# A change to a kernel

A Trainium2 kernel in Tile for eight cores. Each change is traced through the code before it is run; then its result is given, and at the end why.

## The inputs

From the reference program:

~~~python
kernel_name = 'mk_hybrid_d1_jaxref_r4_96247f'
~~~

The reference program's inputs, by name, type and shape, before any split over the cores:

~~~text
L0_attn_a_x: bfloat16 [16, 512, 256]
L0_attn_a_ln_gamma: bfloat16 [256]
L0_attn_a_ln_beta: bfloat16 [256]
L0_attn_a_Wq: bfloat16 [256, 256]
L0_attn_a_bq: bfloat16 [256]
L0_attn_a_Wk: bfloat16 [256, 256]
L0_attn_a_bk: bfloat16 [256]
L0_attn_a_Wv: bfloat16 [256, 256]
L0_attn_a_bv: bfloat16 [256]
L0_attn_a_Wo: bfloat16 [256, 256]
L0_attn_a_bo: bfloat16 [256]
L0_attn_b_Wq: bfloat16 [256, 256]
L0_attn_b_bq: bfloat16 [256]
L0_attn_b_Wk: bfloat16 [256, 256]
L0_attn_b_bk: bfloat16 [256]
L0_attn_b_Wv: bfloat16 [256, 256]
L0_attn_b_bv: bfloat16 [256]
L0_attn_b_Wo: bfloat16 [256, 256]
L0_attn_b_bo: bfloat16 [256]
L0_attn_b_pos_bias: bfloat16 [16, 1023]
L0_ffn_w_gate: bfloat16 [704, 256]
L0_ffn_w_up: bfloat16 [704, 256]
L0_ffn_w_down: bfloat16 [256, 704]
~~~

## The kernel

This version passes the check below. Parts that the changes do not touch are left out, as marked.

~~~python
import numpy as np
import ml_dtypes
import concourse.bass as bass
import concourse.tile as tile
from concourse import mybir
F32 = mybir.dt.float32
BF = mybir.dt.bfloat16
FP16 = mybir.dt.float16
U16 = mybir.dt.uint16
AF = mybir.ActivationFunctionType
ALU = mybir.AluOpType
AX = mybir.AxisListType
PSUM = bass.MemoryType.PSUM
D = 256
L = 512
# ... lines 16 to 18 left out
EPS = 1e-5
NEG = -1.0e9
PFX_A = "L0_attn_a_"
PFX_B = "L0_attn_b_"
# ... lines 23 to 26 left out
def _bf(a):
    return np.asarray(a, np.float32).astype(ml_dtypes.bfloat16)
def _consts():
    c = {}
    c["ident"] = _bf(np.eye(128))
    j64 = np.zeros((128, 64))
    for p in range(128):
        j64[p, 63 - p % 64] = 1.0
    c["j64"] = _bf(j64)
    neg = np.zeros((128, 2, 128))
    i64 = np.zeros((128, 64))
    for p in range(128):
        i64[p, p % 64] = 1.0
        for cc in range(2):
            neg[p, cc, : 64 * cc + p % 64] = NEG
    c["negm"] = _bf(neg.reshape(128, 256))
    c["i64"] = _bf(i64)
    dsel = np.zeros((128, 2, 4, 32))
    sel = np.zeros((128, 4, 2, 128))
    for q in range(4):
        for r in range(4):
            for cc in range(2):
                dsel[32 * r + 16, cc, q, cc * 16 + 4 * q + r] = 1.0
                sel[cc * 16 + 4 * q + r, q, cc, 32 * r : 32 * r + 16] = 1.0
    c["dsel"] = _bf(dsel.reshape(128, 256))
    c["sel"] = _bf(sel.reshape(128, 8 * 128))
    blk = np.zeros((128, 128))
    for p in range(128):
# ... lines 55 to 61 stand in the diff
    rope = np.concatenate([np.cos(fr).T[m], np.sin(fr).T[m]], axis=1).astype(np.float32)
# ... lines 63 to 87 stand in the diff
    nc = k.nc
# ... lines 89 to 175 stand in the diff
                nc.gpsimd.tensor_copy(
                    tp[:, o, :].rearrange("p (h e) -> p h e", e=32)[:, :, 0:16], t[:, o, :].rearrange("p (h e) -> p h e", e=16)
# ... lines 178 to 184 stand in the diff
            nk = 2
        pad = n in ("Wq", "Wk")
# ... lines 187 to 196 stand in the diff
                    wt[:, kk, :].rearrange("p (h e) -> p h e", e=32)[:, :, 0:16], ps[:, kk, :].rearrange("p (h e) -> p h e", e=16)
                )
# ... lines 199 to 229 stand in the diff
    v = nc.vector
    ab = sp.tile([P, C, N], BF, name="qab" + nm)
    v.tensor_scalar(ab[:].bitcast(U16), src[:].bitcast(U16), 0x7FFF, None, ALU.bitwise_and)
    sc = sp.tile([P, C, nb], F32, name="qsc" + nm)
    v.tensor_reduce(sc[:], ab[:].rearrange("p c (b t) -> p c b t", t=16), AX.X, ALU.max)
    v.tensor_scalar(sc[:], sc[:], 1.0 / 6.0, 1e-12, ALU.mult, ALU.max)
    rs = sp.tile([P, C, nb], F32, name="qrs" + nm)
    v.reciprocal(rs[:], sc[:])
    v.tensor_scalar(rs[:], rs[:], 2.0**-14, None, ALU.mult)
    v.tensor_scalar(sc[:], sc[:], 2.0**14, None, ALU.mult)
    xs = sp.tile([P, C, N], FP16, name="qxs" + nm)
    out = sp.tile([P, C, N], BF, name="qout" + nm)
    for c in range(C):
        v.tensor_tensor(
            xs[:, c, :].rearrange("p (b t) -> p b t", t=16),
            src[:, c, :].rearrange("p (b t) -> p b t", t=16),
            rs[:, c, :].unsqueeze(2).to_broadcast([P, nb, 16]),
            ALU.mult,
        )
    q = ab[:].bitcast(U16)
    v.tensor_scalar(q, xs[:].bitcast(U16), -0.25, 1.0 / 512.0, ALU.add, ALU.mult)
    v.tensor_scalar(xs[:].bitcast(U16), q, 512.0, None, ALU.mult)
    for c in range(C):
        v.tensor_tensor(
            out[:, c, :].rearrange("p (t b) -> p b t", t=16),
            xs[:, c, :].rearrange("p (b t) -> p b t", t=16),
            sc[:, c, :].unsqueeze(2).to_broadcast([P, nb, 16]),
            ALU.mult,
        )
    return out
def load_ffn(k, ins):
    nc, sp = k.nc, k.prep
    pid = nc.sync.partition_id()
    k.rawgu = sp.tile([88, 2, D], BF, name="raw_gu")
    for w, n in enumerate(("gate", "up")):
        src = ins["L0_ffn_w_" + n][:, :].rearrange("(b c tt) f -> c tt b f", c=8, tt=2)
        for tt in range(2):
            nc.sync.dma_start(out=k.rawgu[tt * 44 : (tt + 1) * 44, w, :], in_=src[bass.ds(pid, 1), tt])
    k.rawd = sp.tile([32, 1, FF], BF, name="raw_d")
    src = ins["L0_ffn_w_down"][:, :].rearrange("(b c tt) f -> c tt b f", c=8, tt=2)
    for tt in range(2):
        nc.sync.dma_start(out=k.rawd[tt * 16 : (tt + 1) * 16, 0, :], in_=src[bass.ds(pid, 1), tt])
def prep_ffn(k):
    nc, cp, sp = k.nc, k.const, k.prep
# ... lines 274 to 282 stand in the diff
            o = w * 176 + kk * 88
            nc.tensor.transpose(ps[:, o : o + 88], qgu[:, w, kk * 128 : (kk + 1) * 128], k.ident[0:88, 0:88])
    for c in range(6):
        n = 128 if c < 5 else 64
# ... lines 287 to 296 stand in the diff
        inc = cc.remote_dma_broadcast_einops(k.wall[:], mine[:], remote_sem=recv, repeat="R p f -> S p R f")
        cc.wait_inc(recv, inc, acquire=[k.wall[:]])
def w_gu(k, w, kk, n0):
    o = w * 176 + kk * 88
    return k.wall[:, n0 // 88 : n0 // 88 + 4, o : o + 88]
def w_down(k, c, n):
    return k.wall[0:n, :, 352 + 32 * c : 384 + 32 * c]
# ... lines 304 to 316 stand in the diff
def transpose_in(k, src, xt, n0, eng):
    nc = k.nc
    n = src.shape[1]
# ... lines 320 to 326 stand in the diff
    else:
        nc.vector.tensor_copy(dst, ps[:])
def proj(k, xt, w, ch, name):
    nc = k.nc
    ps = mm_tile(k, [128, L], F32, name)
    for kk in range(2):
        nc.tensor.matmul(ps[:], lhsT=w[:, kk, ch * 128 : (ch + 1) * 128], rhs=xt[:, kk, :], start=kk == 0, stop=kk == 1)
    return ps
def proj_v(k, xt, wv, bv, vp):
    nc = k.nc
    for j in range(0, 4, 2):
        ps = mm_tile(k, [128, 2, D], F32, "pv")
        for jj in range(2):
            for kk in range(2):
                nc.tensor.matmul(
                    ps[:, jj, :],
                    lhsT=xt[:, kk, (j + jj) * 128 : (j + jj + 1) * 128],
                    rhs=wv[:, kk, :],
                    start=kk == 0,
# ... lines 346 to 348 left out
        nc.vector.tensor_copy(
            vp[:, j : j + 2, :].rearrange("p j (h e) -> p j h e", e=32)[:, :, :, 0:16],
            ps[:].rearrange("p j (h e) -> p j h e", e=16),
        )
def qk_a(k, st):
    nc = k.nc
    xt = st.xt
    q = k.work.tile([128, 2, L], BF, name="qA", tag="q")
    kt = k.work.tile([128, 4, 2, L], BF, name="kA", tag="k")
    kv = [kt[:, p] for p in range(4)]
    for ch in range(2):
        for i, n in enumerate(("Wq", "Wk")):
            p0 = proj(k, xt, k.wA[n], ch, "p0")
            t1 = k.work.tile([128, L], F32, name="rt1", tag="rt1")
            nc.vector.scalar_tensor_tensor(t1[:], p0[:], k.bA[:, 4 * i + ch : 4 * i + ch + 1], k.cosT, ALU.add, ALU.mult)
            p1 = proj(k, xt, k.wA[n + "r"], ch, "p1")
            t2 = k.work.tile([128, L], F32, name="rt2", tag="rt2")
            nc.vector.scalar_tensor_tensor(t2[:], p1[:], k.bA[:, 4 * i + 2 + ch : 4 * i + 3 + ch], k.sinT, ALU.add, ALU.mult)
            if n == "Wq":
                nc.gpsimd.tensor_tensor(q[:, ch, :], t1[:], t2[:], ALU.add)
            else:
                kr = k.work.tile([128, L], BF, name="kr", tag="kr")
# ... lines 371 to 377 stand in the diff
    xt = st.xt
    q = k.work.tile([128, 4, L], BF, name="qB", tag="q")
    kt = k.work.tile([128, 2, 4, L], BF, name="kB", tag="k")
    for c in range(4):
        p0 = mm_tile(k, [128, L], F32, "p0")
        for kk in range(2):
            nc.tensor.matmul(
                p0[:], lhsT=k.wB["Wq"][:, kk, c * 128 : (c + 1) * 128], rhs=xt[:, kk, :], start=kk == 0, stop=False, skip_group_check=True
# ... lines 386 to 399 stand in the diff
    nc = k.nc
    q0 = ih * HL
    if kind == "A":
        kc, qc = st.kv[2 * quad + p][:, ch], st.q[:, ch]
    else:
        kc, qc = st.kv[p][:, 2 * ch + quad], st.q[:, 2 * ch + quad]
    for c in range(2):
        for x in range(2):
            rows = slice(64 * x, 64 * x + 64)
            nc.tensor.matmul(
                s[64 * c : 64 * c + 64, x, i0:HL],
                lhsT=kc[rows, jb * 128 + 64 * c : jb * 128 + 64 * c + 64],
                rhs=qc[rows, q0 + i0 : q0 + HL],
                start=True,
                stop=kind == "A" and jb // 2 != ih,
                tile_position=(64 * x, 64 * c),
            )
    if kind == "A" and jb // 2 != ih:
        return
    for c in range(2):
        for x in range(2):
            rows = slice(64 * x, 64 * x + 64)
# ... lines 422 to 429 left out
def attention(k, kind, st, vp, ih):
# ... lines 431 to 433 left out
    def pv(o, pt, ch, jb, i0):
        for quad in range(2):
            for r in range(4):
                h = ch * 8 + (4 * (r // 2) + 2 * quad + r % 2 if kind == "A" else 4 * quad + r)
                nc.tensor.matmul(
                    o[32 * r : 32 * r + 32, quad, i0:HL],
                    lhsT=vp[:, jb, 32 * h : 32 * h + 32],
                    rhs=pt[:, 4 * quad + r, i0:HL],
                    start=(jb == 0 and quad == 0),
                    stop=(jb == nj - 1 and quad == 1),
                    tile_position=(0, 32 * r),
                    skip_group_check=True,
                )
        if jb == nj - 1:
            nc.scalar.copy(ob[:, 2 * ch : 2 * ch + 2, :], o[:])
            if ch == 1:
                st.done[ih] = ob
    for ch in range(2):
        o = k.po.tile([128, 2, HL], F32, name="o")
        for jb in range(nj):
            i0 = max(0, jb * 128 - ih * HL) if kind == "A" else 0
            pt = k.ppool.tile([128, 8, HL], BF, name="pt")
            for quad in range(2):
                for p in range(2):
# ... lines 458 to 464 stand in the diff
                    k.pvq.append(lambda o=o, pt=pt, c=ch, j=jb, z=i0: pv(o, pt, c, j, z))
                yield
# ... lines 467 to 474 stand in the diff
    for c in range(2):
        for q in range(4):
            nc.tensor.matmul(den[:], lhsT=k.dsel[:, c, q, :], rhs=ob[:, q, c * 128 : (c + 1) * 128], start=n == 0, stop=n == 7)
            n += 1
# ... lines 479 to 484 stand in the diff
        for q in range(2):
            for c in range(2):
                nc.tensor.matmul(
# ... lines 488 to 500 stand in the diff
            nc.tensor.matmul(ps[:, i, :], lhsT=on[:, q, i * 128 : (i + 1) * 128], rhs=wo[:, q, :], start=q == 0, stop=False)
        nc.tensor.matmul(ps[:, i, :], lhsT=k.ones[0:1, 0:128], rhs=bo[:], start=False, stop=True)
# ... lines 503 to 533 stand in the diff
    st.res = k.resid.tile([128, 4, D], F32, name="resA", tag="r")
    for i in range(4):
        g.tensor_scalar(
            st.res[:, i, :].rearrange("p (t b) -> p t b", t=16),
            xin[:, i, :].rearrange("p (b t) -> p t b", t=16),
            r1[:, i : i + 1],
            nm[:, i : i + 1],
            ALU.mult,
            ALU.add,
        )
# ... lines 544 to 563 stand in the diff
    qp = k.qpool
    ab = qp.tile([128, n, width], BF, name="ab" + nm)
    nc.vector.tensor_scalar(ab[:].bitcast(U16), src[:].bitcast(U16), 0x7FFF, None, ALU.bitwise_and)
    wdt = width
    while wdt > nb:
        hf = wdt // 2
        nc.vector.tensor_tensor(ab[:, :, 0:hf], ab[:, :, 0:hf], ab[:, :, hf:wdt], ALU.max)
        wdt = hf
    sc = qp.tile([128, n, nb], F32, name="sc" + nm)
    nc.vector.tensor_scalar(sc[:], ab[:, :, 0:nb], post / 6.0, 1e-12, ALU.mult, ALU.max)
    rs = qp.tile([128, n, nb], F32, name="rs" + nm)
    nc.vector.reciprocal(rs[:], sc[:])
    rsb = qp.tile([128, n, nb], BF, name="rsb" + nm)
    nc.vector.tensor_scalar(rsb[:], rs[:], post * 2.0**-14, None, ALU.mult)
    scb = qp.tile([128, n, nb], BF, name="scb" + nm)
    nc.vector.tensor_scalar(scb[:], sc[:], 2.0**14, None, ALU.mult)
    xs = src[:].bitcast(FP16)
    def v4(t):
        return t.rearrange("p n (t b) -> p n t b", t=16)
    def bc(t):
        return t[:].unsqueeze(2).to_broadcast([128, n, 16, nb])
# ... lines 585 to 607 stand in the diff
            if tail:
                g = k.ps.tile([128, 2, L], F32, name="s")[:, 0, 0:352]
            else:
                g = mm_tile(k, [128, 352], F32, "g")[:, :]
            u = mm_tile(k, [128, 352], F32, "u")[:, :]
            for w, ps in ((0, g), (1, u)):
                for kk in range(2):
                    nc.tensor.matmul(
                        ps, lhsT=xt[:, kk, ii * 128 : (ii + 1) * 128], rhs=w_gu(k, w, kk, n0), start=kk == 0, stop=kk == 1
                    )
            if tail:
                sg = k.work.tile([128, 352], BF, name="sgt", tag="sg")
                nc.scalar.activation(sg[:], g, AF.Silu)
            else:
                th = k.work.tile([128, 352], F32, name="th", tag="th")
                nc.scalar.activation(th[:], g, AF.Tanh, scale=0.5)
# ... lines 624 to 669 stand in the diff
    k.tc, k.nc = tc, nc
    x = ins["L0_attn_a_x"]
# ... lines 672 to 678 stand in the diff
        tc.tile_pool(name="qpool", bufs=2) as k.qpool,
        tc.tile_pool(name="ps", bufs=2, space=PSUM) as k.ps,
        tc.tile_pool(name="po", bufs=1, space=PSUM) as k.po,
# ... lines 682 to 709 stand in the diff
        def epi_b(b, ih):
            if ih == 0:
                stage(b, "x3")
            yield from epilogue(k, st[b], ih, k.wB["Wo"], k.boB, st[b].x2, st[b].x3)
        def ffn1(b, ih):
            if ih == 0:
                stage(b, "x2")
# ... lines 717 to 723 stand in the diff
                    d[:].rearrange("p (t b) -> p t b", t=16),
# ... lines 725 to 749 stand in the diff
        mine = obf[:, a:b, :].rearrange("p i f -> p (i f)")
        return cc.remote_dma_broadcast_einops(every[n][:, :, :], mine, remote_sem=sem, repeat="R p f -> S p R f")
    def store(n):
        a, b = spans[n]
        for r in range(8):
            eng = nc.sync if r % 2 == 0 else nc.scalar
            eng.dma_start(out=o[r, :, a:b, :], in_=every[n][:, r, :].rearrange("p (i f) -> p i f", f=D))
    with tc.collective(replica_groups=[list(range(8))], shared_outs=[e[:, :, :] for e in every], sems=2) as cc:
        s0, s1 = cc.sems
        inc0 = send(cc, 0, s0)
        last()
        cc.wait_inc(s0, inc0, acquire=[every[0][:, :, :]])
        store(0)
        inc1 = send(cc, 1, s1)
        cc.wait_inc(s1, inc1, acquire=[every[1][:, :, :]])
        store(1)
~~~

## The check

Each version is built for the chip and then run in the instruction-level simulator with its race detector on. The run must end, and the outputs must be finite and agree with the reference within bounds. A version can fail by a data race, a semaphore race, a deadlock, NaN or inf, wrong values, a read of memory that it has not written, or a refusal by the build. The simulator fills memory that was never written with NaN and refuses most reads of bytes that still belong to an earlier tile. Tile gives a tile its slot at its first write; tiles of one tag take their slots in the order in which the code first writes them, while other ready work may be reordered; a deadlock over slots is found when the kernel is built. The race detector takes semaphore waits and drains, with what follows from them, as order. Queue order serves between TensorE's matmuls and transposes, except in the row-tile case below; on another engine it does not order a compute instruction's write after an earlier compute instruction's read, whatever the distance. It also counts as data races, when nothing orders them, two engines on one PSUM bank and 32-partition quadrant, reads included; two matmuls from different row tiles of one tiling mode into one bank and quadrant; and two Pool instructions in which different Q7 cores both read or both write the same 16 partitions, the cores being counted from each operand's start partition. A wait on an engine's compute instruction covers its earlier compute instructions. Most reads of SBUF or PSUM bytes last written under another tensor's name are refused, padding included.

## Change 1, to the kernel above

~~~diff
--- before.py
+++ after.py
@@ -55,7 +55,7 @@
         if p % 32 < 16:
             blk[p, p // 32 * 32 + 16] = -STAND_BETA * 4.0
     c["blk"] = _bf(blk)
-    c["ones"] = _bf(np.ones((128, L)))
+    c["ones"] = _bf(np.ones((128, 128)))
     inv = 1.0 / 10000.0 ** (np.arange(0, 16, 2, dtype=np.float32) / 16)
     fr = np.arange(L, dtype=np.float32)[:, None] * inv[None, :].astype(np.float32)
     m = (np.arange(128) % 16) // 2
@@ -63,25 +63,38 @@
     p = np.arange(128)
     masks = [(p // 16) % 4 == e for e in range(4)] + [(p // 32) % 2 == e for e in range(2)]
     masks = np.stack(masks, axis=1).astype(np.float32)
-    c["f32c"] = np.concatenate([rope, masks, -0.5 * np.ones((128, 4), np.float32)], axis=1)
+    c["rope"] = rope
+    c["small"] = np.concatenate([masks, -0.5 * np.ones((128, 4), np.float32)], axis=1)
     return c
 class Ctx:
     pass
 def load_consts(k):
     nc, cp = k.nc, k.const
     cs = _consts()
-    for name, arr in cs.items():
-        d = nc.inline_tensor(arr, name="cst_" + name)
-        t = cp.tile(list(arr.shape), F32 if arr.dtype == np.float32 else BF, name="c_" + name)
-        nc.scalar.dma_start(out=t[:], in_=d[:, :])
-        setattr(k, name, t)
-    k.dsel = k.dsel[:].rearrange("p (c q m) -> p c q m", c=2, q=4)
-    k.sel = k.sel[:].rearrange("p (q c m) -> p q c m", q=4, c=2)
-    k.cosT = k.f32c[:, 0:L]
-    k.sinT = k.f32c[:, L : 2 * L]
-    k.mA = [k.f32c[:, 2 * L + e : 2 * L + e + 1] for e in range(4)]
-    k.mB = [k.f32c[:, 2 * L + 4 + e : 2 * L + 5 + e] for e in range(2)]
-    k.mhalf = k.f32c[:, 2 * L + 6 : 2 * L + 10]
+    first = ("ident", "ones")
+    later = ("i64", "negm", "j64", "dsel", "sel", "blk")
+    for group, names in (("c0", first), ("c1", later)):
+        arr = np.concatenate([cs[n] for n in names], axis=1)
+        d = nc.inline_tensor(arr, name="cst_" + group)
+        t = cp.tile(list(arr.shape), BF, name=group)
+        k.loads[group] = lambda t=t, d=d: nc.scalar.dma_start(out=t[:], in_=d[:, :])
+        o = 0
+        for n in names:
+            w = cs[n].shape[1]
+            setattr(k, n, t[:, o : o + w])
+            o += w
+    for n in ("rope", "small"):
+        d = nc.inline_tensor(cs[n], name="cst_" + n)
+        t = cp.tile(list(cs[n].shape), F32, name=n)
+        k.loads[n] = lambda t=t, d=d: nc.scalar.dma_start(out=t[:], in_=d[:, :])
+        setattr(k, n, t)
+    k.dsel = k.dsel.rearrange("p (c q m) -> p c q m", c=2, q=4)
+    k.sel = k.sel.rearrange("p (q c m) -> p q c m", q=4, c=2)
+    k.cosT = k.rope[:, 0:L]
+    k.sinT = k.rope[:, L : 2 * L]
+    k.mA = [k.small[:, e : e + 1] for e in range(4)]
+    k.mB = [k.small[:, 4 + e : 5 + e] for e in range(2)]
+    k.mhalf = k.small[:, 6:10]
 def mm_tile(k, shape, dt, name):
     return k.pmm.tile(shape, dt, name=name, tag="mm")
 def row_to_col(k, dst_ap, row_ap):
@@ -89,87 +102,107 @@
     n = row_ap.shape[1] // 128
     ps = mm_tile(k, [128, n], F32, "r2c")
     for i in range(n):
-        nc.tensor.matmul(ps[:, i : i + 1], lhsT=row_ap[:, i * 128 : (i + 1) * 128], rhs=k.one32[:], start=True, stop=True)
+        nc.tensor.matmul(
+            ps[:, i : i + 1], lhsT=row_ap[:, i * 128 : (i + 1) * 128], rhs=k.ones[0:1, 0:1], start=True, stop=True
+        )
     nc.vector.tensor_copy(dst_ap, ps[:, :])
 def prep_a(k, ins):
     nc, cp, sp = k.nc, k.const, k.prep
-    w = {}
-    for n in ("Wq", "Wk", "Wv"):
-        t = sp.tile([128, 2, D], BF, name="raw_" + n, tag="raw", bufs=4)
-        nc.sync.dma_start(out=t[:], in_=ins[PFX_A + n][:, :].rearrange("(k p) o -> p k o", p=128))
-        w[n] = t
-    gam = sp.tile([128, 2], BF, name="gam")
-    bet = sp.tile([128, 2], BF, name="bet")
-    rows = sp.tile([1, 4 * D], BF, name="rowsA", tag="rows")
-    nc.scalar.dma_start(out=gam[:], in_=ins[PFX_A + "ln_gamma"][:].rearrange("(k p) -> p k", p=128))
-    nc.scalar.dma_start(out=bet[:], in_=ins[PFX_A + "ln_beta"][:].rearrange("(k p) -> p k", p=128))
-    for i, n in enumerate(("bq", "bk", "bv", "bo")):
-        nc.scalar.dma_start(out=rows[:, i * D : (i + 1) * D], in_=ins[PFX_A + n][:].rearrange("(a f) -> a f", a=1))
-    gam32 = sp.tile([128, 2], F32, name="gam32")
-    nc.vector.tensor_copy(gam32[:], gam[:])
-    k.one32 = cp.tile([1, 1], F32, name="one32")
-    nc.vector.memset(k.one32[:], 1.0)
     k.wA = {}
     for n in ("Wq", "Wk", "Wv"):
-        t = cp.tile([128, 2, D], BF, name="wA_" + n)
-        for kk in range(2):
-            if n == "Wq":
-                nc.vector.tensor_scalar(t[:, kk, :], w[n][:, kk, :], gam32[:, kk : kk + 1], 0.25, ALU.mult, ALU.mult)
-            else:
-                nc.vector.tensor_scalar(t[:, kk, :], w[n][:, kk, :], gam32[:, kk : kk + 1], None, ALU.mult)
-        k.wA[n] = t
-        if n != "Wv":
-            r = cp.tile([128, 2, D], BF, name="wAr_" + n)
-            tv = t[:].rearrange("p k (m two) -> p k m two", two=2)
-            rv = r[:].rearrange("p k (m two) -> p k m two", two=2)
-            nc.scalar.mul(rv[:, :, :, 0], tv[:, :, :, 1], -1.0)
-            nc.scalar.copy(rv[:, :, :, 1], tv[:, :, :, 0])
-            k.wA[n + "r"] = r
-    brow = sp.tile([1, 4 * D], F32, name="browA", tag="brow")
+        k.wA[n] = cp.tile([128, 2, D], BF, name="wA_" + n)
+    k.brow = sp.tile([1, 8, 128], BF, name="browA", tag="browA")
     k.bvA = cp.tile([1, D], BF, name="bvA")
-    for i, n in enumerate(("Wq", "Wk", "Wv")):
-        ps = mm_tile(k, [1, D], F32, "brow")
-        for kk in range(2):
-            nc.tensor.matmul(ps[:], lhsT=bet[:, kk : kk + 1], rhs=w[n][:, kk, :], start=kk == 0, stop=kk == 1)
-        if n == "Wv":
-            nc.vector.tensor_tensor(k.bvA[:], ps[:], rows[:, 2 * D : 3 * D], ALU.add)
-        else:
-            dst = brow[:, 2 * i * D : (2 * i + 1) * D]
-            rot = brow[:, (2 * i + 1) * D : (2 * i + 2) * D].rearrange("a (m two) -> a m two", two=2)
-            nc.vector.tensor_tensor(dst, ps[:], rows[:, i * D : (i + 1) * D], ALU.add)
-            if n == "Wq":
-                nc.vector.tensor_scalar(dst, dst, 0.25, None, ALU.mult)
-            dv = dst.rearrange("a (m two) -> a m two", two=2)
-            nc.vector.tensor_scalar(rot[:, :, 0], dv[:, :, 1], -1.0, None, ALU.mult)
-            nc.vector.tensor_copy(rot[:, :, 1], dv[:, :, 0])
-    k.bA = cp.tile([128, 8], F32, name="bA")
-    row_to_col(k, k.bA[:], brow[:, :])
-    wo = sp.tile([128, 4, D], BF, name="raw_Wo", tag="wopad")
+    k.gam = cp.tile([128, D], BF, name="gam")
+    k.bet = cp.tile([128, D], BF, name="bet")
+    def ld_w(n):
+        nc.sync.dma_start(out=k.wA[n][:], in_=ins[PFX_A + n][:, :].rearrange("(k p) o -> p k o", p=128))
+    def ld_row(dst, n):
+        nc.sync.dma_start(out=dst, in_=ins[PFX_A + n][:].rearrange("(a f) -> a f", a=1))
+    def ld_bcast(dst, n):
+        src = ins[PFX_A + n][:]
+        nc.scalar.dma_start(out=dst[:], in_=bass.AP(src.tensor, src.offset, [[0, 128], [1, D]]))
+    k.loads["small"]()
+    ld_bcast(k.gam, "ln_gamma")
+    ld_bcast(k.bet, "ln_beta")
+    k.loads["c0"]()
+    k.loads["rope"]()
+    for i, n in enumerate(("q", "k")):
+        ld_w("W" + n)
+        ld_row(k.brow[:, 4 * i : 4 * i + 2, :].rearrange("a c f -> a (c f)"), "b" + n)
+    ld_w("Wv")
+    ld_row(k.bvA[:], "bv")
+    k.loads["c1"]()
+def bias_a(k):
+    nc = k.nc
+    for n in ("Wq", "Wk"):
+        t = k.wA[n]
+        r = k.const.tile([128, 2, D], BF, name="wAr_" + n)
+        tv = t[:].rearrange("p k (m two) -> p k m two", two=2)
+        rv = r[:].rearrange("p k (m two) -> p k m two", two=2)
+        nc.scalar.mul(rv[:, :, :, 0], tv[:, :, :, 1], -1.0)
+        nc.gpsimd.tensor_copy(rv[:, :, :, 1], tv[:, :, :, 0])
+        k.wA[n + "r"] = r
+    v = k.brow[:].rearrange("a (i j c) (m two) -> a i j (c m) two", i=2, j=2, two=2)
+    nc.vector.tensor_scalar(v[:, :, 1, :, 0], v[:, :, 0, :, 1], -1.0, None, ALU.mult)
+    nc.vector.tensor_copy(v[:, :, 1, :, 1], v[:, :, 0, :, 0])
+    k.bA = k.const.tile([128, 8], F32, name="bA")
+    row_to_col(k, k.bA[:], k.brow[:].rearrange("a c f -> a (c f)"))
+def load_wo(k, ins):
+    nc, cp, sp = k.nc, k.const, k.prep
+    k.rawWo = wo = sp.tile([128, 4, D], BF, name="raw_Wo", tag="wopad")
     nc.gpsimd.memset(wo[:], 0.0)
     src = ins[PFX_A + "Wo"][:, :].rearrange("(c x u p d) o -> x p d c u o", c=2, x=2, u=2, p=2)
     for r in range(4):
         for c in range(2):
             nc.sync.dma_start(out=wo[32 * r : 32 * r + 16, 2 * c : 2 * c + 2, :], in_=src[r // 2, r % 2][:, c])
+    k.rowboA = sp.tile([1, D], BF, name="rowboA")
+    nc.sync.dma_start(out=k.rowboA[:], in_=ins[PFX_A + "bo"][:].rearrange("(a f) -> a f", a=1))
+def prep_wo(k):
+    nc, cp, wo = k.nc, k.const, k.rawWo
     k.woA = cp.tile([128, 4, D], BF, name="woA")
     for q in range(4):
-        nc.scalar.copy(k.woA[:, q, :].rearrange("p (t b) -> p t b", t=16), wo[:, q, :].rearrange("p (b t) -> p t b", t=16))
-    k.boA = perm_row(k, "A", rows[:, 3 * D : 4 * D])
+        nc.gpsimd.tensor_copy(k.woA[:, q, :].rearrange("p (t b) -> p t b", t=16), wo[:, q, :].rearrange("p (b t) -> p t b", t=16))
+    k.boA = perm_row(k, "A", k.rowboA[:])
+    yield 0.0, 0.0, 2.5
 def perm_row(k, tagn, row):
     out = k.const.tile([1, D], BF, name="bo" + tagn)
     k.nc.vector.tensor_copy(out[:].rearrange("a (t b) -> a t b", t=16), row.rearrange("a (b t) -> a t b", t=16))
     return out
-def prep_b(k, ins):
+def load_b(k, ins):
     nc, cp, sp = k.nc, k.const, k.prep
-    k.wB = {}
+    k.rawB = {}
     for n in ("Wq", "Wk", "Wv", "Wo"):
-        t = sp.tile([128, 2, D], BF, name="rawB_" + n, tag="raw", bufs=4)
+        t = sp.tile([128, 2, D], BF, name="rawB_" + n)
         src = ins[PFX_B + n]
         if n == "Wo":
             for kk in range(2):
-                nc.sync.dma_start(
-                    out=t[:, kk, :],
-                    in_=src[:, :].rearrange("(b t) f -> t b f", t=16)[8 * kk : 8 * kk + 8],
-                )
+                nc.sync.dma_start(out=t[:, kk, :], in_=src[:, :].rearrange("(b t) f -> t b f", t=16)[8 * kk : 8 * kk + 8])
+        else:
+            nc.sync.dma_start(out=t[:], in_=src[:, :].rearrange("(k p) f -> p k f", p=128))
+        k.rawB[n] = t
+    k.rowsB = sp.tile([1, 3 * D], BF, name="rowsB")
+    for i, n in enumerate(("bq", "bk", "bo")):
+        nc.sync.dma_start(out=k.rowsB[:, i * D : (i + 1) * D], in_=ins[PFX_B + n][:].rearrange("(a f) -> a f", a=1))
+    k.bvB = cp.tile([1, D], BF, name="bvB")
+    nc.sync.dma_start(out=k.bvB[:], in_=ins[PFX_B + "bv"][:].rearrange("(a f) -> a f", a=1))
+    base = ins[PFX_B + "pos_bias"][:, :]
+    k.T = []
+    for c in range(8):
+        t = cp.tile([128, 960], BF, name=f"T{c}")
+        for g in range(2):
+            src = bass.AP(base.tensor, base.offset + (4 * (c // 2) + c % 2 + 2 * g) * 1023, [[1, 64], [1, 960]])
+            nc.sync.dma_start(out=t[64 * g : 64 * g + 64, :], in_=src)
+        k.T.append(t)
+def prep_b(k):
+    nc, cp, sp = k.nc, k.const, k.prep
+    k.wB = {}
+    rows = k.rowsB
+    prow = sp.tile([1, 4 * D], BF, name="prowB")
+    nc.gpsimd.memset(prow[:], 0.0)
+    for n in ("Wq", "Wk", "Wv", "Wo"):
+        t = k.rawB[n]
+        if n == "Wo":
             tp = sp.tile([128, 2, 512], BF, name="padB_" + n, tag="wopad")
             nc.gpsimd.memset(tp[:], 0.0)
             for o in range(2):
@@ -178,7 +211,6 @@
                 )
             nk = 4
         else:
-            nc.sync.dma_start(out=t[:], in_=src[:, :].rearrange("(k p) f -> p k f", p=128))
             tp = sp.tile([128, 2, D], BF, name="permB_" + n, tag="perm")
             for o in range(2):
                 nc.gpsimd.tensor_copy(tp[:, o, :].rearrange("p (t b) -> p t b", t=16), t[:, o, :].rearrange("p (b t) -> p t b", t=16))
@@ -187,10 +219,11 @@
         wt = cp.tile([128, nk, 512 if pad else D], BF, name="wB_" + n)
         if pad:
             nc.gpsimd.memset(wt[:], 0.0)
+        yield 0.0, 0.0, 4.0
         ps = mm_tile(k, [128, nk, D], BF, "wBt")
         for kk in range(nk):
             for o in range(2):
-                nc.tensor.transpose(ps[:, kk, o * 128 : (o + 1) * 128], tp[:, o, kk * 128 : (kk + 1) * 128], k.ident[:])
+                nc.tensor.transpose(ps[:, kk, o * 128 : (o + 1) * 128], tp[:, o, kk * 128 : (kk + 1) * 128], k.ident)
         if pad:
             for kk in range(2):
                 nc.vector.tensor_copy(
@@ -199,31 +232,17 @@
         else:
             nc.vector.tensor_copy(wt[:], ps[:])
         k.wB[n] = wt
-        yield
-    rows = sp.tile([1, 3 * D], BF, name="rowsB", tag="rowsB")
-    prow = sp.tile([1, 4 * D], F32, name="prowB", tag="brow")
-    nc.vector.memset(prow[:], 0.0)
-    for i, n in enumerate(("bq", "bk", "bo")):
-        nc.sync.dma_start(out=rows[:, i * D : (i + 1) * D], in_=ins[PFX_B + n][:].rearrange("(a f) -> a f", a=1))
+        yield 0.4, 0.6, 1.0
     for i, n in enumerate(("bq", "bk")):
         pv = prow[:, i * 512 : (i + 1) * 512].rearrange("a (h e) -> a h e", e=32)
         nc.vector.tensor_copy(pv[:, :, 0:16], rows[:, i * D : (i + 1) * D].rearrange("a (h e) -> a h e", e=16))
         if n == "bk":
             nc.vector.memset(pv[:, :, 16:17], 1.0)
-    k.bvB = cp.tile([1, D], BF, name="bvB")
-    nc.sync.dma_start(out=k.bvB[:], in_=ins[PFX_B + "bv"][:].rearrange("(a f) -> a f", a=1))
     k.bB = cp.tile([128, 8], F32, name="bB")
+    yield 0.0, 0.5, 1.0
     row_to_col(k, k.bB[:], prow[:, :])
     k.boB = perm_row(k, "B", rows[:, 2 * D : 3 * D])
-    yield
-    base = ins[PFX_B + "pos_bias"][:, :]
-    k.T = []
-    for c in range(8):
-        t = cp.tile([128, 960], BF, name=f"T{c}")
-        for g in range(2):
-            src = bass.AP(base.tensor, base.offset + (4 * (c // 2) + c % 2 + 2 * g) * 1023, [[1, 64], [1, 960]])
-            nc.sync.dma_start(out=t[64 * g : 64 * g + 64, :], in_=src)
-        k.T.append(t)
+    yield 0.4, 0.3, 0.0
 def quant_w(k, src, P, C, N, nm):
     nc, sp = k.nc, k.prep
     nb = N // 16
@@ -274,9 +293,9 @@
     mine = sp.tile([128, 544], BF, name="wmine")
     nc.gpsimd.memset(mine[:, 512:544], 0.0)
     qgu = quant_w(k, k.rawgu, 88, 2, D, "gu")
-    yield
+    yield 0.0, 3.5, 0.0
     qd = quant_w(k, k.rawd, 32, 1, FF, "d")
-    yield
+    yield 0.0, 3.5, 0.8
     ps = mm_tile(k, [128, 544], BF, "wt")
     for w in range(2):
         for kk in range(2):
@@ -287,10 +306,10 @@
         nc.tensor.transpose(ps[0:n, 352 + 32 * c : 384 + 32 * c], qd[:, 0, c * 128 : c * 128 + n], k.ident[0:32, 0:32])
     nc.scalar.copy(mine[:, 0:512], ps[:, 0:512])
     nc.scalar.copy(mine[0:64, 512:544], ps[0:64, 512:544])
-    yield
+    yield 0.6, 0.0, 1.0
     k.wall = cp.tile([128, 8, 544], BF, name="wall")
     share_weights(k, mine)
-    yield
+    yield 0.0, 0.0, 0.0
 def share_weights(k, mine):
     with k.tc.collective(replica_groups=[list(range(8))], shared_outs=[k.wall[:]], sems=1) as cc:
         (recv,) = cc.sems
@@ -304,13 +323,13 @@
 def ln_stats(k, tiles):
     nc = k.nc
     n = len(tiles)
-    st = k.small.tile([128, n, 6], F32, name="bnst")
-    mv = k.small.tile([128, n, 2], F32, name="bnmv")
+    st = k.sm.tile([128, n, 6], F32, name="bnst")
+    mv = k.sm.tile([128, n, 2], F32, name="bnmv")
     for i in range(n):
         nc.vector.bn_stats(st[:, i, :], tiles[i])
         nc.vector.bn_aggr(mv[:, i, :], st[:, i, :])
-    ve = k.small.tile([128, n], F32, name="bnve")
-    rstd = k.small.tile([128, n], F32, name="bnrs")
+    ve = k.sm.tile([128, n], F32, name="bnve")
+    rstd = k.sm.tile([128, n], F32, name="bnrs")
     nc.gpsimd.tensor_scalar(ve[:], mv[:, :, 1], EPS, None, ALU.add)
     nc.gpsimd.tensor_tensor(rstd[:], ve[:], k.mhalf[:, 0:n], ALU.pow)
     return mv, rstd
@@ -320,7 +339,7 @@
     ps = mm_tile(k, [128, 2, n * 128], BF, "tin")
     for i in range(n):
         for kk in range(2):
-            nc.tensor.transpose(ps[:, kk, i * 128 : (i + 1) * 128], src[:, i, kk * 128 : (kk + 1) * 128], k.ident[:])
+            nc.tensor.transpose(ps[:, kk, i * 128 : (i + 1) * 128], src[:, i, kk * 128 : (kk + 1) * 128], k.ident)
     dst = xt[:, :, n0 * 128 : (n0 + n) * 128]
     if eng == "act":
         nc.scalar.copy(dst, ps[:])
@@ -371,7 +390,7 @@
                 nc.gpsimd.tensor_tensor(kr[:], t1[:], t2[:], ALU.add)
                 for p in range(4):
                     nc.vector.tensor_scalar(kv[p][:, ch, :], kr[:], k.mA[p], None, ALU.mult)
-            yield
+            yield 0.9, 1.4, 0.0
     st.q, st.kv = q, kv
 def qk_b(k, st):
     nc = k.nc
@@ -386,14 +405,15 @@
             )
         sq = k.work.tile([128, L], BF, name="sq", tag="sq")
         nc.scalar.activation(sq[:], p0[:], AF.Square, bias=k.bB[:, c : c + 1])
-        nc.tensor.matmul(p0[:], lhsT=k.blk[:], rhs=sq[:], start=False, stop=True, skip_group_check=True)
-        nc.vector.tensor_scalar(q[:, c, :], p0[:], k.bB[:, c : c + 1], 0.25, ALU.add, ALU.mult)
         p1 = proj(k, xt, k.wB["Wk"], c, "p1")
         kr = k.work.tile([128, L], BF, name="kr", tag="kr")
         nc.scalar.activation(kr[:], p1[:], AF.Identity, bias=k.bB[:, 4 + c : 5 + c])
         for p in range(2):
             nc.vector.tensor_scalar(kt[:, p, c, :], kr[:], k.mB[p], None, ALU.mult)
-        yield
+        yield 0.9, 0.0, 0.6
+        nc.tensor.matmul(p0[:], lhsT=k.blk, rhs=sq[:], start=False, stop=True, skip_group_check=True)
+        nc.vector.tensor_scalar(q[:, c, :], p0[:], k.bB[:, c : c + 1], 0.25, ALU.add, ALU.mult)
+        yield 0.3, 0.4, 0.0
     st.q, st.kv = q, [kt[:, p] for p in range(2)]
 HL = L // 2
 def scores(k, kind, st, s, ch, jb, ih, i0, quad, p):
@@ -458,7 +478,7 @@
                     s = k.ps.tile([128, 2, L], F32, name="s")
                     scores(k, kind, st, s, ch, jb, ih, i0, quad, p)
                     b = 4 * quad + p
-                    nc.scalar.activation(pt[:, b : b + 3 : 2, i0:HL], s[:, :, i0:HL], AF.Exp)
+                    nc.scalar.activation(pt[:, b : b + 3 : 2, i0:HL], s[:, :, i0:HL], AF.Exp, scale=0.25 if kind == "A" else 1.0)
                 if quad == 0 and k.pvq:
                     k.pvq.pop(0)()
                 if quad == 1:
@@ -467,8 +487,10 @@
 def flush(k):
     while k.pvq:
         k.pvq.pop(0)()
-def normalise(k, st, ih):
-    nc = k.nc
+def epilogue(k, st, ih, wo, bo, res, dst):
+    nc = k.nc
+    while st.done[ih] is None:
+        yield None
     ob = st.done[ih]
     den = mm_tile(k, [32, 128], F32, "den")
     n = 0
@@ -479,6 +501,7 @@
     rdb = k.work.tile([32, 128], BF, name="rdb", tag="rdb")
     with nc.allow_low_precision("bf16 softmax normaliser"):
         nc.vector.reciprocal(rdb[:], den[:])
+    yield 0.5, 0.9, 0.4
     on = k.work.tile([128, 4, HL], BF, name="on", tag="on")
     for ch in range(2):
         rb = mm_tile(k, [128, 2, HL], F32, "rb")
@@ -488,13 +511,7 @@
                     rb[:, q, c * 128 : (c + 1) * 128], lhsT=k.sel[0:32, 2 * ch + q, c, :], rhs=rdb[:], start=True, stop=True
                 )
         nc.vector.tensor_tensor(on[:, 2 * ch : 2 * ch + 2, :], ob[:, 2 * ch : 2 * ch + 2, :], rb[:], ALU.mult)
-    return on
-def epilogue(k, st, ih, wo, bo, res, dst):
-    nc = k.nc
-    while st.done[ih] is None:
-        yield
-    on = normalise(k, st, ih)
-    yield
+    yield 0.5, 1.2, 0.3
     ps = mm_tile(k, [128, 2, D], F32, "op")
     for i in range(2):
         for q in range(4):
@@ -503,31 +520,41 @@
     sl = slice(2 * ih, 2 * ih + 2)
     nc.vector.tensor_tensor(dst[:, sl, :], ps[:], res[:, sl, :], ALU.add)
     st.done[ih] = None
-    yield
 def pro_a(k, b, st):
     nc = k.nc
     xin = k.xin[b]
-    mv, rstd = ln_stats(k, [xin[:, i, :] for i in range(4)])
-    t = k.small.tile([128, 4], F32, name="lt")
-    r12 = k.small.tile([128, 4], F32, name="lr12")
-    r1 = k.small.tile([128, 4], F32, name="lr1")
-    nm = k.small.tile([128, 4], F32, name="lnm")
     g = nc.gpsimd
-    g.tensor_tensor(t[:], rstd[:], rstd[:], ALU.mult)
-    g.tensor_tensor(t[:], t[:], mv[:, :, 1], ALU.mult)
-    g.tensor_scalar(t[:], t[:], EPS, None, ALU.add)
+    sts = k.sm.tile([128, 4, 6], F32, name="bnst")
+    mv = k.sm.tile([128, 4, 2], F32, name="bnmv")
+    for i in range(4):
+        nc.vector.bn_stats(sts[:, i, :], xin[:, i, :])
+        nc.vector.bn_aggr(mv[:, i, :], sts[:, i, :])
+    t = k.sm.tile([128, 4], F32, name="lt")
+    r12 = k.sm.tile([128, 4], F32, name="lr12")
+    g.tensor_scalar(t[:], mv[:, :, 1], 1.0 + EPS, EPS * EPS, ALU.mult, ALU.add)
     g.tensor_tensor(r12[:], t[:], k.mhalf, ALU.pow)
-    g.tensor_tensor(r12[:], r12[:], rstd[:], ALU.mult)
+    xg = k.resid.tile([128, 4, D], F32, name="xgA", tag="r")
     xh = k.work.tile([128, 4, D], BF, name="xhA", tag="xh")
     for i in range(4):
-        nc.vector.tensor_scalar(xh[:, i, :], xin[:, i, :], mv[:, i, 0:1], r12[:, i : i + 1], ALU.subtract, ALU.mult)
-    yield
+        nc.vector.scalar_tensor_tensor(xg[:, i, :], xin[:, i, :], mv[:, i, 0:1], k.gam[:], ALU.subtract, ALU.mult)
+    for i in range(4):
+        nc.vector.scalar_tensor_tensor(xh[:, i, :], xg[:, i, :], r12[:, i : i + 1], k.bet[:], ALU.mult, ALU.add)
+    yield 0.0, 5.0, 1.5
+    nc.gpsimd.memset(k.vp[b][:], 1.0)
     st.xt = k.work.tile([128, 2, L], BF, name="xtA", tag="xt")
     transpose_in(k, xh, st.xt, 0, "act")
-    yield
+    if b == 0:
+        bias_a(k)
+    yield 0.5, 0.0, 1.3
     yield from qk_a(k, st)
     proj_v(k, st.xt, k.wA["Wv"], k.bvA, k.vp[b])
-    yield
+    yield 1.0, 1.2, 0.2
+    ve = k.sm.tile([128, 4], F32, name="lve")
+    rstd = k.sm.tile([128, 4], F32, name="lrs")
+    r1 = k.sm.tile([128, 4], F32, name="lr1")
+    nm = k.sm.tile([128, 4], F32, name="lnm")
+    g.tensor_scalar(ve[:], mv[:, :, 1], EPS, None, ALU.add)
+    g.tensor_tensor(rstd[:], ve[:], k.mhalf, ALU.pow)
     g.tensor_scalar(r1[:], rstd[:], 1.0, None, ALU.add)
     g.tensor_tensor(nm[:], mv[:, :, 0], rstd[:], ALU.mult)
     g.tensor_scalar(nm[:], nm[:], -1.0, None, ALU.mult)
@@ -544,20 +571,24 @@
 def ln_perm(k, x, ih, nm):
     nc = k.nc
     mv, rstd = ln_stats(k, [x[:, 2 * ih + i, :] for i in range(2)])
-    xh = k.work.tile([128, 2, D], BF, name="xh" + nm, tag="xh2")
+    xh = k.work.tile([128, 2, D], BF, name="xh" + nm, tag="xh" + nm)
     for i in range(2):
         nc.vector.tensor_scalar(xh[:, i, :], x[:, 2 * ih + i, :], mv[:, i, 0:1], rstd[:, i : i + 1], ALU.subtract, ALU.mult)
     return xh
 def pro_b(k, b, st):
+    while not st.x2done[0] or not hasattr(k, "boB"):
+        yield None
     st.xt = k.work.tile([128, 2, L], BF, name="xtB", tag="xt")
     for ih in range(2):
+        while not st.x2done[ih]:
+            yield None
         xh = ln_perm(k, st.x2, ih, "B")
-        yield
+        yield 0.0, 1.5, 1.6
         transpose_in(k, xh, st.xt, 2 * ih, "dve")
-        yield
+        yield 0.25, 0.3, 0.4
     yield from qk_b(k, st)
     proj_v(k, st.xt, k.wB["Wv"], k.bvB, k.vp[b])
-    yield
+    yield 1.0, 1.2, 0.0
 def quant_act(k, src, n, width, nm, post=1.0):
     nc = k.nc
     nb = width // 16
@@ -585,23 +616,18 @@
     nc.vector.tensor_tensor(v4(xs), v4(src[:]), bc(rsb), ALU.mult)
     nc.vector.tensor_scalar(src[:].bitcast(U16), src[:].bitcast(U16), MAGIC, MAGIC, ALU.add, ALU.subtract)
     xq = ab
-    for i in range(n):
-        nc.gpsimd.tensor_tensor(
-            xq[:, i, :].rearrange("p (t b) -> p t b", t=16),
-            xs[:, i, :].rearrange("p (t b) -> p t b", t=16),
-            scb[:, i, :].unsqueeze(1).to_broadcast([128, 16, nb]),
-            ALU.mult,
-        )
+    nc.vector.tensor_tensor(v4(xq[:]), v4(xs), bc(scb), ALU.mult)
     return xq
 def ffn_gen(k, x, ih, emit, tail=False):
     nc = k.nc
     xh = ln_perm(k, x, ih, "F")
-    yield
     xq = quant_act(k, xh, 2, D, "x")
-    yield
+    yield 0.7, 4.2, 1.8
+    while not hasattr(k, "wall"):
+        yield None
     xt = k.work.tile([128, 2, HL], BF, name="xtF", tag="xtf")
     transpose_in(k, xq, xt, 0, "dve")
-    yield
+    yield 0.25, 0.35, 0.4
     h = k.qpool.tile([128, 2, FF], BF, name="h")
     for ii in range(2):
         for n0 in range(0, FF, 352):
@@ -624,46 +650,34 @@
                 sg = k.work.tile([128, 352], F32, name="sg", tag="sg")
                 nc.vector.scalar_tensor_tensor(sg[:], th[:], 1.0, g, ALU.add, ALU.mult)
             nc.vector.tensor_tensor(h[:, ii, n0 : n0 + 352], sg[:], u, ALU.mult)
-            yield
+            if ii == 0 or n0 == 0:
+                yield 0.65, 0.5 if tail else 0.9, 0.0
     hq = quant_act(k, h, 2, FF, "h", post=1.0 if tail else 0.5)
-    yield
+    yield 0.65, 4.8, 0.8
+    hts = []
     for ii in range(2):
         ps = mm_tile(k, [128, 6, 128], BF, "ht")
         for c in range(6):
             n = 128 if c < 5 else 64
-            nc.tensor.transpose(ps[0:n, c, :], hq[:, ii, c * 128 : c * 128 + n], k.ident[:])
-        ht = k.work.tile([128, 6, 128], BF, name="htT", tag="ht")
+            nc.tensor.transpose(ps[0:n, c, :], hq[:, ii, c * 128 : c * 128 + n], k.ident)
+        ht = k.work.tile([128, 6, 128], BF, name="htT", tag="ht", bufs=4)
         nc.scalar.copy(ht[:, 0:5, :], ps[:, 0:5, :])
         nc.scalar.copy(ht[0:64, 5, :], ps[0:64, 5, :])
-        yield
+        hts.append(ht)
+        yield 0.4, 0.0, 0.8 * ii
+    for ii, ht in enumerate(hts):
         d = mm_tile(k, [128, D], F32, "dn")
         for c in range(6):
             n = 128 if c < 5 else 64
             nc.tensor.matmul(d[:], lhsT=ht[0:n, c, :], rhs=w_down(k, c, n), start=c == 0, stop=c == 5)
         emit(2 * ih + ii, d)
-        yield
+        yield 0.7, 0.35, 0.0
 def run(gen):
     for _ in gen:
         pass
 def chain(*gens):
     for g in gens:
         yield from g
-def merge(main, n_main, other, n_other):
-    i = j = 0
-    live = True
-    for _ in main:
-        i += 1
-        while live and j * n_main < i * n_other:
-            try:
-                next(other)
-                j += 1
-            except StopIteration:
-                live = False
-    if live:
-        k = 0
-        for _ in other:
-            k += 1
-            assert k < 1000
 def kernel(tc, ins, outs):
     nc = tc.nc
     k = Ctx()
@@ -672,7 +686,7 @@
     with (
         tc.tile_pool(name="const", bufs=1) as k.const,
         tc.tile_pool(name="prep", bufs=1) as k.prep,
-        tc.tile_pool(name="small", bufs=3) as k.small,
+        tc.tile_pool(name="sm", bufs=3) as k.sm,
         tc.tile_pool(name="work", bufs=2) as k.work,
         tc.tile_pool(name="resid", bufs=5) as k.resid,
         tc.tile_pool(name="ppool", bufs=3) as k.ppool,
@@ -682,28 +696,32 @@
         tc.tile_pool(name="pmm", bufs=3, space=PSUM) as k.pmm,
     ):
         k.pvq = []
+        k.loads = {}
         k.xin = []
         for b in range(2):
-            t = k.const.tile([128, 4, D], BF, name=f"xin{b}")
-            nc.sync.dma_start(out=t[:], in_=x[b].rearrange("(i p) f -> p i f", p=128))
-            k.xin.append(t)
+            k.xin.append(k.const.tile([128, 4, D], BF, name=f"xin{b}"))
         load_consts(k)
-        k.vp = []
-        for b in range(2):
-            t = k.const.tile([128, 4, 512], BF, name=f"vp{b}")
-            nc.gpsimd.memset(t[:], 1.0)
-            k.vp.append(t)
+        def ld_x(b):
+            nc.sync.dma_start(out=k.xin[b][:], in_=x[b].rearrange("(i p) f -> p i f", p=128))
+        ld_x(0)
         prep_a(k, ins)
+        ld_x(1)
         load_ffn(k, ins)
+        load_wo(k, ins)
+        load_b(k, ins)
+        k.vp = [k.const.tile([128, 4, 512], BF, name=f"vp{b}") for b in range(2)]
         obf = k.const.tile([128, 8, D], BF, name="obf")
         st = [Ctx(), Ctx()]
         for s_ in st:
             s_.done = [None, None]
+            s_.x2done = [False, False]
         def stage(b, name):
             t = k.resid.tile([128, 4, D], F32, name=name, tag="r")
             setattr(st[b], name, t)
             return t
         def epi_a(b, ih):
+            while not hasattr(k, "boA"):
+                yield None
             if ih == 0:
                 stage(b, "x1")
             yield from epilogue(k, st[b], ih, k.woA, k.boA, st[b].res, st[b].x1)
@@ -717,7 +735,8 @@
             def emit(i, d):
                 nc.vector.tensor_tensor(st[b].x2[:, i, :], d[:], st[b].x1[:, i, :], ALU.add)
             yield from ffn_gen(k, st[b].x1, ih, emit)
-        def ffn2(b, ih, tail=False):
+            st[b].x2done[ih] = True
+        def ffn2(b, ih):
             def emit(i, d):
                 nc.vector.tensor_tensor(
                     obf[:, 4 * b + i, :].rearrange("p (b t) -> p t b", t=16),
@@ -725,25 +744,96 @@
                     st[b].x3[:, i, :].rearrange("p (t b) -> p t b", t=16),
                     ALU.add,
                 )
-            yield from ffn_gen(k, st[b].x3, ih, emit, tail)
+            yield from ffn_gen(k, st[b].x3, ih, emit, b == 1 and ih == 1)
         def att(kind, b, ih):
             return attention(k, kind, st[b], k.vp[b], ih)
-        run(pro_a(k, 0, st[0]))
-        merge(att("A", 0, 0), 8, pro_a(k, 1, st[1]), 10)
-        merge(att("A", 0, 1), 16, chain(prep_ffn(k), epi_a(0, 0), prep_b(k, ins)), 14)
-        merge(att("A", 1, 0), 8, chain(epi_a(0, 1), ffn1(0, 0)), 16)
-        merge(att("A", 1, 1), 16, chain(ffn1(0, 1), pro_b(k, 0, st[0])), 22)
-        merge(att("B", 0, 0), 16, chain(epi_a(1, 0), epi_a(1, 1), ffn1(1, 0)), 20)
-        merge(att("B", 0, 1), 16, chain(ffn1(1, 1), pro_b(k, 1, st[1])), 22)
-        merge(att("B", 1, 0), 16, chain(epi_b(0, 0), epi_b(0, 1), ffn2(0, 0)), 20)
-        merge(att("B", 1, 1), 16, chain(ffn2(0, 1), epi_b(1, 0), ffn2(1, 0)), 30)
-        flush(k)
-        run(epi_b(1, 1))
-        gather(k, outs, obf, lambda: run(ffn2(1, 1, True)))
+        def half(epi, ffn, b, ih):
+            return chain(epi(b, ih), ffn(b, ih))
+        fa = [[Stream(half(epi_a, ffn1, b, ih), True, 600 - 200 * ih) for ih in range(2)] for b in range(2)]
+        fb = [[Stream(half(epi_b, ffn2, b, ih), True, 200 - 200 * ih) for ih in range(2)] for b in range(2)]
+        pb = [Stream(pro_b(k, b, st[b]), False, 800) for b in range(2)]
+        prep = Stream(chain(prep_ffn(k), prep_wo(k)))
+        prepb = Stream(prep_b(k))
+        pa1 = Stream(pro_a(k, 1, st[1]))
+        with tc.manual_schedule(engines={mybir.EngineType.PE, mybir.EngineType.Pool}):
+            run(pro_a(k, 0, st[0]))
+        with tc.manual_schedule(engines={mybir.EngineType.PE}):
+            sched = Sched(
+                k,
+                [
+                    (att("A", 0, 0), ()),
+                    (att("A", 0, 1), ()),
+                    (att("A", 1, 0), (pa1,)),
+                    (att("A", 1, 1), ()),
+                    (att("B", 0, 0), (pb[0],)),
+                    (att("B", 0, 1), ()),
+                    (att("B", 1, 0), (pb[1],)),
+                    (att("B", 1, 1), ()),
+                ],
+                [pa1, prep, *fa[0], prepb, pb[0], *fa[1], pb[1], *fb[0], *fb[1]],
+            )
+            sched.run()
+            flush(k)
+            sched.finish(fb[0])
+        gather(k, outs, obf, lambda: sched.finish(fb[1]))
+class Stream:
+    def __init__(self, gen, limited=False, boost=0):
+        self.gen, self.limited, self.boost = gen, limited, boost
+        self.ready, self.done = 0.0, False
+class Sched:
+    MAIN_PE, MAIN_ACT = 0.65, 0.96
+    def __init__(self, k, mains, streams):
+        self.k, self.mains, self.streams = k, mains, streams
+        self.pe = self.dve = self.act = 0.0
+    def eligible(self):
+        out, limited = [], 0
+        for s in self.streams:
+            if s.done:
+                continue
+            if s.limited:
+                limited += 1
+                if limited > 2:
+                    continue
+            out.append(s)
+        return out
+    def step(self, s):
+        self.pe = max(self.pe, s.ready)
+        try:
+            with self.k.tc.high_priority(offset=s.boost):
+                r = next(s.gen)
+        except StopIteration:
+            s.done = True
+            return True
+        if r is None:
+            s.ready = self.pe + 0.5
+            return False
+        pe, dve, extra = r
+        self.pe += pe
+        if dve:
+            self.dve = max(self.pe, self.dve) + dve
+            s.ready = self.dve + extra
+        else:
+            s.ready = self.pe + extra
+        return True
+    def finish(self, needs):
+        idle = 0
+        while not all(s.done for s in needs):
+            s = min(self.eligible(), key=lambda s: s.ready)
+            idle = 0 if self.step(s) else idle + 1
+            assert idle < 100, "streams blocked"
+    def run(self):
+        for main, needs in self.mains:
+            self.finish(needs)
+            for _ in main:
+                self.pe = max(self.pe + self.MAIN_PE, self.act - self.MAIN_ACT)
+                self.act = max(self.act, self.pe) + self.MAIN_ACT
+                for s in self.eligible():
+                    if s.ready <= self.pe:
+                        self.step(s)
 def gather(k, outs, obf, last):
     nc, tc = k.nc, k.tc
     o = outs[0][:, :, :].rearrange("a (i p) f -> (a i) p f", p=128).rearrange("(r i) p f -> r p i f", r=8)
-    spans = ((0, 6), (6, 8))
+    spans = ((0, 4), (4, 8))
     every = [nc.dram_tensor(f"every{n}", [128, 8, (b - a) * D], BF) for n, (a, b) in enumerate(spans)]
     def send(cc, n, sem):
         a, b = spans[n]
~~~

### Trace

1. Hunks in order.
- Constants: `ones` shrinks to [128,128]; f32c splits into `rope` and `small`; bf16 constants are packed into tiles `c0` and `c1`, with DMAs deferred in `k.loads`.
- `row_to_col`: bf16 row times `k.ones[0:1, 0:1]`.
- `prep_a`/`bias_a`: raw weights go into `wA`; gamma and beta are broadcast; rotated copies come later.
- `load_wo`/`prep_wo`, `load_b`/`prep_b`: loads are split from work; `prow` becomes bf16.
- Yields carry costs; pool `small` becomes `sm`; Exp gains a scale.
- `qk_b`: `p0` is held over a yield.
- `pro_a`: new LN algebra, `xg` in tag "r", vp memset.
- `quant_act`: Pool loop becomes one Vector op. `ht` gets bufs=4.
- `Sched` replaces `merge`, with manual PE order; gather spans become (0,4),(4,8).

2. Constants. `c0` is 128+128 = 256 columns. `c1` is 64+256+64+256+1024+128 = 1792, cut by running `o` in the concatenation order. Are all four deferred loads issued? `prep_a` calls small, c0, rope and c1, all before `pro_a` runs. `small` holds 6 mask columns and 4 of -0.5, so `k.small[:, 6:10]` is right. `k.small` now names a tile, and the printed stats code uses `k.sm`. The printed use `k.ones[0:1, 0:128]` fits 128 columns. Lines 346-348 and 422-429 are left out.

3. LN algebra. The old factor was rstd·(rstd²·var+eps)^-1/2, which is (var+eps·var+eps²)^-1/2. The new `1.0 + EPS, EPS * EPS` then pow -0.5 gives the same. `xg=(x-mean)*gam`, `xh=xg*r12+bet`; gamma leaves the weights and bet@W leaves the biases, so `bvA` as plain bv agrees. The 0.25 leaves Wq and bq and returns as `scale=0.25 if kind == "A"`; masked scores become -2.5e8, still zero after Exp. Kind B keeps 0.25 in `q`.

4. Bias layout. `browA` [1,8,128]: rows 0,1 are bq, 2,3 its rotation, 4,5 bk, 6,7 its rotation. In the view, c steps 128 and m steps 2 for 64, so (c m) merges to 128 elements at step 2. Rotation writes -odd to even and even to odd, matching `wAr`. `bA` columns 4i+ch and 4i+2+ch match. The 1024-long row gives 8 matmuls into 8 columns, both operands bf16; each column is written once, so `start=True` clearing bits loses nothing. Every `brow` byte is written by DMA or by the two Vector ops.

5. Quantiser. `v4(xs)` and `bc(scb)` are [128,n,16,nb]: partition plus three dims, the form already used with `rsb`. Both inputs are SBUF tiles starting at partition 0, so the Trainium skill's warning about two SBUF inputs in different quadrants does not apply.

6. PSUM slots. `ps` takes 2×2 banks, `po` 1, `pmm` 3: 8 in all. Is `p0` over a yield a deadlock with PE in code order? At the yield `p0` holds one slot; `p1` is released by the Identity activation. Another stream needs at most two at once (`g`, `u`), and both are read before its yield. Tile takes slots from a free pool, so two slots keep turning while `p0` is held. A second `p0` holder would break this: pb[1]'s `qk_b` needs x2done[1][1], hence A(1,1)'s `done`, whose last PV is popped in B(0,0), which starts only after `finish((pb[0],))`. Only one holder exists. The ffn, epilogue and prep tiles are evacuated before their yields.

7. Tag "r", 5 slots, now ten tiles. First trips: xg0 and res0; xg1 dies in pa1's first step. When x1_1 is first written, live are at most res0, res1, x1_0, x2_0, x1_1: five. x2_1 is written at fa[1][0]'s end, which needs A(1,0)'s done, set during A(1,1); fa[0][1]'s epilogue was unblocked back in A(1,0), so res0 should be dead: res1, x1_0, x2_0, x1_1, x2_1, five. x3_0 requires three of the `fa` streams finished: res1, x1_1, x2_0, x2_1, x3_0, five. Last: x2_0, x2_1, x3_0, x3_1. It fits exactly.

8. Other two-slot tags. `q`/`k`: qB0 follows x2done[0][1], after A(0,1)'s scores; qB1 follows A(1,1). `xt`: xtA1 and xtB0, then xtB1 after pa1. `abx`, `h`, `xtf`, `on`, `rdb`: one per limited stream, and `limited > 2` admits two. `ht`: two per stream, four slots. `bnmv` (3): pa1 holds one across yields, the rest are short.

9. `wopad` has one slot for raw_Wo and padB_Wo. prep reaches `prep_wo` after five yields (about 15 units), prepb reaches Wo after three rounds of about 6. Even reversed, the copies are Pool work and Pool is not manual in the second block, so they could go first.

10. `ob`: its allocation at 431-433 is left out. Each old `ob` gets its epilogue soon after `done`; B(0,0) starts after both fa[0] end, B(1,0) after both fa[1] end, so the epilogues run well before the third `ob` copy.

11. Python order. Could fa[0][1] read `st[b].x1` before it is staged? Blocked streams share `ready = pe + 0.5` and list order puts ih=0 first, so `stage` runs first. `res` for batch 1 exists since pa1 leads the list and fa[1][0] needs a whole fa[0] stream done. Is `idle < 100` reachable? Blocked streams advance pe by 0.5 each round; with about four of them and gaps of about 7, some 56 idle steps.

12. `vp`: the memset precedes `proj_v`; B's rewrite waits on x2done, after A's PV closures are emitted. Pool operands added start at partition 0, so Q7 cores keep their own partitions.

13. Gather: send 0 reads obf[0:4], complete after `sched.finish(fb[0])`. `last` writes 4:8 and send 1 follows. Sizes come from the spans. fb[1][1] in the tail uses `k.ps` only after B(1,1) is flushed.

14. SBUF grows by `ht` +3 KiB per partition, split `xh` tags +2 KiB and gamma/beta 1 KiB, less some row space and `ones`; no total can be formed from what is printed.

15. Weighing. No wrong value, unwritten read or unordered access was found. The riskiest new access is `p0` held under manual PE order with three `mm` slots, closed by every other stream evacuating before its yield; next is tag "r", full at five. The residual risk is a slot deadlock or unseen space. A pass is forecast.

Verdict before the run: it passes the check (chance of passing: 77 in 100).

### Result

The version passed the check.

## Why change 1 passed

A near version read memory that it had not written, or went out of bounds:

~~~text
concourse.bass_interp.WorkerFailure: Worker process crashed during simulation: 3 (exit code 1), 8 (exit code 1)
Worker 3 raised RuntimeError: Attempt to read data for sbuf tensor obf_214 (id: 39) accessed memory that's partially uninitialized
(The other workers' errors are in this exception's `raised`, and on stderr.)
~~~

From that version to this one:

~~~diff
--- before.py
+++ after.py
@@ -390,5 +390,5 @@
                 nc.gpsimd.tensor_tensor(kr[:], t1[:], t2[:], ALU.add)
                 for p in range(4):
-                    (nc.gpsimd if p % 2 else nc.vector).tensor_scalar(kv[p][:, ch, :], kr[:], k.mA[p], None, ALU.mult)
+                    nc.vector.tensor_scalar(kv[p][:, ch, :], kr[:], k.mA[p], None, ALU.mult)
             yield 0.9, 1.4, 0.0
     st.q, st.kv = q, kv
@@ -410,5 +410,5 @@
         nc.scalar.activation(kr[:], p1[:], AF.Identity, bias=k.bB[:, 4 + c : 5 + c])
         for p in range(2):
-            nc.gpsimd.tensor_scalar(kt[:, p, c, :], kr[:], k.mB[p], None, ALU.mult)
+            nc.vector.tensor_scalar(kt[:, p, c, :], kr[:], k.mB[p], None, ALU.mult)
         yield 0.9, 0.0, 0.6
         nc.tensor.matmul(p0[:], lhsT=k.blk, rhs=sq[:], start=False, stop=True, skip_group_check=True)
@@ -758,4 +758,5 @@
         with tc.manual_schedule(engines={mybir.EngineType.PE, mybir.EngineType.Pool}):
             run(pro_a(k, 0, st[0]))
+        with tc.manual_schedule(engines={mybir.EngineType.PE}):
             sched = Sched(
                 k,
@@ -833,5 +834,5 @@
     nc, tc = k.nc, k.tc
     o = outs[0][:, :, :].rearrange("a (i p) f -> (a i) p f", p=128).rearrange("(r i) p f -> r p i f", r=8)
-    spans = ((0, 6), (6, 8))
+    spans = ((0, 4), (4, 8))
     every = [nc.dram_tensor(f"every{n}", [128, 8, (b - a) * D], BF) for n, (a, b) in enumerate(spans)]
     def send(cc, n, sem):
~~~

The change leaves what is unfinished of both second-batch `fb[1]` streams to the `last` callback, where the old kernel left only `ffn2(1, 1)`: before `gather` only `sched.finish(fb[0])` is called, and `fb[1]` is finished inside `last()`, after `send(cc, 0, s0)` is issued. The old kernel ran `ffn2(1, 0)` before `gather`, so its `(0, 6)` span was full by then.

`emit` writes `obf[:, 4 * b + i, :]`, so the two `fb[0]` streams fill slices 0 to 3, while `fb[1][0]` fills 4 and 5. `finish` returns as soon as its own streams are done, so it promises nothing for 4 and 5. `spans = ((0, 4), (4, 8))` makes the first send read only slices 0 to 3; the second, after `last()`, reads 4 to 7.

The near version kept `((0, 6), (6, 8))` and stopped on a read of `obf_214`, "partially uninitialized". The message gives no slice, but only `send` reads `obf`, slices 0 to 3 are written before send 0, and 6 and 7 are read only after `last()`, so it was 4, 5 or both. Its other differing lines, the engine of the masked K copies and the Pool manual schedule, do not touch `obf`; separately they are not run. The rule that decides is the checker's refusal of unwritten bytes, which the message shows. The writers come from the code.

On a chip. No chip run of this version is shown, and a pass in the simulator leaves that open.

The trace in hindsight. The forecast was right. Step 13 decided it: send 0 reads slices 0 to 3, all written once `sched.finish(fb[0])` returns. The riskiest place named, `p0` over a yield, was a different one, though sound.

Step 9 is false: "after five yields (about 15 units)". `prep_ffn` has four, and their DVE, PE and extra costs sum to 9.4; the fifth yield is `prep_wo`'s own. Its conclusion stands.

Step 10 rested on left-out lines for `ob`; step 7's "should be dead" and step 11's idle count of 56 were estimates. The pass settles the slot, space and idle doubts for this build.

To carry over. When producers move past a send or into a callback, list which slices are written before the send is issued and compare them with the slice range it reads.
